# A change to a kernel

A Trainium2 kernel in Tile for eight cores. Each change is traced through the code before it is run; then its result is given, and at the end why.

## The inputs

From the reference program:

~~~python
kernel_name = 'mk_decoder_postln_d1_seqx_r4_5dc5e0'
~~~

The reference program's inputs, by name, type and shape, before any split over the cores:

~~~text
x: bfloat16 [4, 512, 256]
ctx_512: bfloat16 [4, 512, 128]
L0_attn_emb_weight: bfloat16 [32, 16]
L0_attn_qkv_w: bfloat16 [3072, 256]
L0_attn_o_w: bfloat16 [256, 1024]
L0_xattn_Wk: bfloat16 [256, 256]
L0_xattn_bk: bfloat16 [256]
L0_xattn_Wq: bfloat16 [256, 256]
L0_xattn_bq: bfloat16 [256]
L0_xattn_Wv: bfloat16 [256, 256]
L0_xattn_bv: bfloat16 [256]
L0_xattn_Wck: bfloat16 [128, 256]
L0_xattn_bck: bfloat16 [256]
L0_xattn_Wcq: bfloat16 [256, 256]
L0_xattn_bcq: bfloat16 [256]
L0_xattn_Wcv: bfloat16 [128, 256]
L0_xattn_bcv: bfloat16 [256]
L0_xattn_Wp: bfloat16 [256, 256]
L0_xattn_bp: bfloat16 [256]
L0_ffn_W1: bfloat16 [256, 64]
L0_ffn_b1: bfloat16 [64]
L0_ffn_W2: bfloat16 [64, 8]
L0_ffn_b2: bfloat16 [8]
L0_ffn_Wa: bfloat16 [8, 256, 1024]
L0_ffn_Wb: bfloat16 [8, 1024, 256]
~~~

## The kernel

This version passes the check below.

~~~python
from contextlib import nullcontext
import numpy as np
from concourse import mybir, bass
from concourse.masks import make_identity
from concourse.replica_groups import get_hbm_peer
FP = mybir.dt.float32
BF = mybir.dt.bfloat16
U32 = mybir.dt.uint32
AF = mybir.ActivationFunctionType
ALU = mybir.AluOpType
AX = mybir.AxisListType
EPS = 1e-5
FIRST = [0, 1, 2, 3, 4, 5, 6, 7, 8, 12, 16, 23, 32, 46, 64, 91]
def input_shard_spec():
    return {}
def bucket_onehot(n):
    oh = np.zeros((32, n), np.float32)
    for u in range(n):
        rel = u - 511 if n == 1024 else 511 - u
        d = sum(1 for f in FIRST if f <= abs(rel)) - 1
        oh[(16 if rel > 0 else 0) + d, u] = 1.0
    import ml_dtypes
    return oh.astype(ml_dtypes.bfloat16).view(np.uint16).view(np.float32)
def route(nc, K, pooled, psum, sbuf, first=lambda: None, second=lambda: None, early=lambda tix: None):
    PE, DVE, ACT = nc.tensor, nc.vector, nc.scalar
    ph = psum()
    for c in range(2):
        PE.matmul(ph[0:64, 0:1], K["w1f"][:, c, :], pooled[:, c:c + 1], start=c == 0, stop=c == 1)
    hb = sbuf([64, 128], FP, "hb")
    ACT.activation(hb[:], ph[0:64, 0:1].broadcast_to([64, 128]), AF.Tanh, bias=K["b1c"][:])
    first()
    pl = psum()
    PE.matmul(pl[:, 0:8], hb[:], K["w2f"][:], start=True, stop=True)
    second()
    lg = sbuf([128, 8], FP, "lg")
    DVE.tensor_tensor(lg[:], pl[:, 0:8], K["b2r"][:], ALU.add)
    top = sbuf([128, 8], FP, "top")
    DVE.max(top[:], lg[:])
    ntop = sbuf([128, 1], FP, "ntop")
    DVE.tensor_scalar(ntop[:], top[:, 0:1], -1.0, None, ALU.mult)
    tix = sbuf([128, 8], U32, "tix")
    DVE.max_index(tix[:], top[:], lg[:])
    DVE.tensor_scalar(tix[:], tix[:], 7, None, ALU.min)
    early(tix)
    tw = sbuf([128, 4], FP, "tw")
    ACT.activation(tw[:, 0:3], top[:, 0:3], AF.Exp, bias=ntop[:], accum_out=tw[:, 3:4])
    rw = sbuf([128, 1], FP, "rw")
    DVE.reciprocal(rw[:], tw[:, 3:4])
    twn = sbuf([128, 3], FP, "twn")
    DVE.tensor_scalar(twn[:], tw[:, 0:3], rw[:], None, ALU.mult)
    return tix, twn
def careful_path(tc, W, out, K):
    nc = tc.nc
    PE, DVE, ACT, POOL, SP = nc.tensor, nc.vector, nc.scalar, nc.gpsimd, nc.sync
    ident, hmask = K["ident"], K["hmask"]
    with tc.sbuf_pool(name="f1", bufs=1) as fp, tc.sbuf_pool(name="f2", bufs=1) as fw, tc.psum_pool(name="fps", bufs=2) as fps:
        def T(shape, dt, name):
            return fp.tile(shape, dt, name="f_" + name)
        def R(shape, dt, name):
            return fw.tile(shape, dt, name="g_" + name, tag="g_" + name)
        def ps(shape, dt=FP, tag="fS"):
            return fps.tile(shape, dt, name=tag, tag=tag)
        def transposed(dst, blocks):
            pt = ps([128, 128 * len(blocks)], BF, "fT")
            for i, blk in enumerate(blocks):
                PE.transpose(pt[:, 128 * i:128 * i + 128], blk, ident[:])
            DVE.tensor_copy(dst, pt[:])
        def layernorm(src, dst):
            stt, mv, rs = R([128, 6], FP, "bs"), R([128, 2], FP, "mv"), R([128, 1], FP, "rs")
            DVE.bn_stats(stt[:], src)
            DVE.bn_aggr(mv[:], stt[:])
            DVE.tensor_scalar(mv[:, 1:2], mv[:, 1:2], EPS, None, ALU.add)
            POOL.tensor_tensor(rs[:], mv[:, 1:2], K["mhalf"][:, 0:1], ALU.pow)
            DVE.tensor_scalar(dst, src, mv[:, 0:1], rs[:], ALU.subtract, ALU.mult)
        def attend(sc, v):
            mx, sm, rc = R([128, 1], FP, "mx"), R([128, 1], FP, "sm"), R([128, 1], FP, "rc")
            DVE.tensor_reduce(mx[:], sc[:], axis=AX.X, op=ALU.max)
            DVE.tensor_scalar(mx[:], mx[:], -1.0, None, ALU.mult)
            P = R([128, 512], BF, "P")
            ACT.activation(P[:], sc[:], AF.Exp, bias=mx[:], accum_out=sm[:])
            DVE.reciprocal(rc[:], sm[:])
            PT = R([128, 512], BF, "PT")
            transposed(PT[:], [P[:, 128 * t:128 * t + 128] for t in range(4)])
            n = v(0).shape[-1]
            o = ps([128, n], FP, "fO")
            for t in range(4):
                PE.matmul(o[:], PT[:, 128 * t:128 * t + 128], v(t), start=t == 0, stop=t == 3)
            return o, rc
        wT = T([128, 2, 3072], BF, "wT")
        for j in range(6):
            wn = R([128, 4, 256], BF, "wn")
            SP.dma_start(out=wn[:], in_=W["attn_qkv_w"][512 * j:512 * j + 512].rearrange("(t p) f -> p t f", p=128))
            for c in range(2):
                transposed(wT[:, c, 512 * j:512 * j + 512], [wn[:, t, 128 * c:128 * c + 128] for t in range(4)])
        own = T([128, 2, 1024], BF, "own")
        SP.dma_start(out=own[:], in_=W["attn_o_w"][:, :].rearrange("(t p) f -> p t f", p=128))
        owT = T([128, 8, 256], BF, "owT")
        for f in range(8):
            transposed(owT[:, f, :], [own[:, t, 128 * f:128 * f + 128] for t in range(2)])
        emb = T([32, 16], BF, "emb")
        SP.dma_start(out=emb[:], in_=W["attn_emb_weight"][:, :])
        ohp = T([32, 512], FP, "ohp")
        oh_full = nc.inline_tensor(bucket_onehot(1024), name="oh_full")
        SP.dma_start(out=ohp[:], in_=oh_full[:, :])
        tbl = T([16, 1024], BF, "tbl")
        for i in range(2):
            pt = ps([128, 512])
            PE.matmul(pt[0:16, :], emb[:], ohp[:].bitcast(BF)[:, 512 * i:512 * i + 512], start=True, stop=True)
            DVE.tensor_copy(tbl[:, 512 * i:512 * i + 512], pt[0:16, :])
        xw = {}
        for n in ("Wq", "Wk", "Wv", "Wcq", "Wck", "Wcv"):
            ct = 1 if n in ("Wck", "Wcv") else 2
            xw[n] = T([128, ct, 256], BF, n)
            SP.dma_start(out=xw[n][:], in_=W["xattn_" + n][:, :].rearrange("(t p) f -> p t f", p=128))
        br = T([1, 4, 256], BF, "br")
        bc = T([128, 2, 4], FP, "bc")
        for i, n in enumerate(("bq", "bk", "bcq", "bck")):
            SP.dma_start(out=br[0:1, i, :], in_=W["xattn_" + n][:].rearrange("(o f) -> o f", o=1))
        pt = ps([128, 512])
        for f in range(2):
            for i in range(4):
                PE.matmul(pt[:, 4 * f + i:4 * f + i + 1], br[0:1, i, 128 * f:128 * f + 128], K["ones_r"][:, 0:1], start=True, stop=True)
        DVE.tensor_copy(bc[:].rearrange("p a b -> p (a b)"), pt[:, 0:8])
        x, xT = T([128, 4, 256], BF, "x"), T([128, 2, 512], BF, "xT")
        ctxn, ctxT = T([128, 4, 128], BF, "ctxn"), T([128, 512], BF, "ctxT")
        QT, KT, V = T([128, 8, 512], BF, "QT"), T([128, 8, 512], BF, "KT"), T([128, 4, 1024], BF, "V")
        a, aT = T([128, 4, 1024], BF, "a"), T([128, 8, 512], BF, "aT")
        x1, x2, o = (T([128, 4, 256], BF, n) for n in ("x1", "x2", "o"))
        p2 = {n: T([128, 2, 512], BF, "p" + n) for n in ("Wq", "Wk", "Wcq", "Wck")}
        V2, VC = T([128, 4, 256], BF, "V2"), T([128, 4, 256], BF, "VC")
        y, yT = T([128, 4, 256], BF, "y"), T([128, 2, 512], BF, "yT")
        acc = T([128, 4, 256], FP, "acc")
        def widen(src, dst):
            for t in range(4):
                pt = ps([128, 256], BF, "fT")
                for c in range(2):
                    PE.transpose(pt[:, 128 * c:128 * c + 128], src[:, t, 128 * c:128 * c + 128], ident[:])
                DVE.tensor_copy(dst[:, :, 128 * t:128 * t + 128], pt[:].rearrange("p (c q) -> p c q", c=2))
        with tc.For_i(0, 4, 1) as b:
            SP.dma_start(out=x[:], in_=W["x"][bass.ds(b, 1)].rearrange("o (t p) f -> p (o t) f", p=128))
            SP.dma_start(out=ctxn[:], in_=W["ctx_512"][bass.ds(b, 1)].rearrange("o (t p) f -> p (o t) f", p=128))
            widen(x, xT)
            transposed(ctxT[:], [ctxn[:, t, :] for t in range(4)])
            for dst, base in ((QT, 0), (KT, 1024)):
                for p in range(8):
                    pt = ps([128, 512])
                    for c in range(2):
                        PE.matmul(pt[:], wT[:, c, base + 128 * p:base + 128 * p + 128], xT[:, c, :], start=c == 0, stop=c == 1)
                    DVE.tensor_copy(dst[:, p, :], pt[:])
            for t in range(4):
                for i in range(2):
                    pt = ps([128, 512])
                    for c in range(2):
                        PE.matmul(pt[:], xT[:, c, 128 * t:128 * t + 128], wT[:, c, 2048 + 512 * i:2560 + 512 * i], start=c == 0, stop=c == 1)
                    DVE.tensor_copy(V[:, t, 512 * i:512 * i + 512], pt[:])
            for h in range(16):
                B = R([128, 896], BF, "B")
                s = tbl[h:h + 1, 127:1023]
                SP.dma_start(out=B[:], in_=bass.AP(s.tensor, s.offset, [list(s.ap[0]), [-1, 128], [1, 896]]))
                r = 64 * (h % 2)
                for q in range(4):
                    S = ps([128, 512])
                    PE.matmul(S[:], QT[r:r + 64, h // 2, 128 * q:128 * q + 128], KT[r:r + 64, h // 2, :], start=True, stop=True)
                    sc = R([128, 512], FP, "sc")
                    DVE.scalar_tensor_tensor(sc[:], S[:], 0.125, B[:, 384 - 128 * q:896 - 128 * q], ALU.mult, ALU.add)
                    po, rc = attend(sc, lambda t: V[:, t, 64 * h:64 * h + 64])
                    DVE.tensor_scalar(a[:, q, 64 * h:64 * h + 64], po[:], rc[:], None, ALU.mult)
            for q in range(4):
                pt = ps([128, 1024], BF, "fT")
                for f in range(8):
                    PE.transpose(pt[:, 128 * f:128 * f + 128], a[:, q, 128 * f:128 * f + 128], ident[:])
                DVE.tensor_copy(aT[:, :, 128 * q:128 * q + 128], pt[:].rearrange("p (f q) -> p f q", f=8))
            for q in range(4):
                po = ps([128, 256])
                PE.matmul(po[:], ident[:], x[:, q, :], start=True, stop=False)
                for f in range(8):
                    PE.matmul(po[:], aT[:, f, 128 * q:128 * q + 128], owT[:, f, :], start=False, stop=f == 7)
                layernorm(po[:], x1[:, q, :])
            widen(x1, xT)
            for i, n in enumerate(("Wq", "Wk", "Wcq", "Wck")):
                for f in range(2):
                    pt = ps([128, 512])
                    if n == "Wck":
                        PE.matmul(pt[:], xw[n][:, 0, 128 * f:128 * f + 128], ctxT[:], start=True, stop=True)
                    else:
                        for c in range(2):
                            PE.matmul(pt[:], xw[n][:, c, 128 * f:128 * f + 128], xT[:, c, :], start=c == 0, stop=c == 1)
                    DVE.tensor_scalar(p2[n][:, f, :], pt[:], bc[:, f, i:i + 1], None, ALU.add)
            for t in range(4):
                pt = ps([128, 512])
                for c in range(2):
                    PE.matmul(pt[:, 0:256], xT[:, c, 128 * t:128 * t + 128], xw["Wv"][:, c, :], start=c == 0, stop=c == 1)
                PE.matmul(pt[:, 256:512], ctxT[:, 128 * t:128 * t + 128], xw["Wcv"][:, 0, :], start=True, stop=True)
                DVE.tensor_copy(V2[:, t, :], pt[:, 0:256])
                DVE.tensor_copy(VC[:, t, :], pt[:, 256:512])
            for h in range(16):
                f = h // 8
                km, kc = R([128, 512], BF, "km"), R([128, 512], BF, "kc")
                DVE.tensor_scalar(km[:], p2["Wk"][:, f, :], hmask[:, h % 8:h % 8 + 1], None, ALU.mult)
                DVE.tensor_scalar(kc[:], p2["Wck"][:, f, :], hmask[:, h % 8:h % 8 + 1], None, ALU.mult)
                for q in range(4):
                    dst = y[:, q, 16 * h:16 * h + 16]
                    for self_, qn, key, val in ((True, "Wq", km, V2), (False, "Wcq", kc, VC)):
                        S = ps([128, 512])
                        PE.matmul(S[:], p2[qn][:, f, 128 * q:128 * q + 128], key[:], start=True, stop=True)
                        sc = R([128, 512], FP, "sc")
                        DVE.tensor_scalar(sc[:], S[:], 0.25, None, ALU.mult)
                        if self_:
                            POOL.affine_select(out=sc[:], in_=sc[:], pattern=[[-1, 512]], compare_op=ALU.is_ge, fill=-1e38, base=128 * q, channel_multiplier=1)
                        po, rc = attend(sc, lambda t: val[:, t, 16 * h:16 * h + 16])
                        if self_:
                            ys = R([128, 16], FP, "ys")
                            DVE.tensor_scalar(ys[:], po[:], rc[:], None, ALU.mult)
                        else:
                            DVE.scalar_tensor_tensor(dst, po[:], rc[:], ys[:], ALU.mult, ALU.add)
            widen(y, yT)
            for q in range(4):
                po = ps([128, 256])
                PE.matmul(po[:], ident[:], x1[:, q, :], start=True, stop=False)
                PE.matmul(po[:], K["ones_r"][:, 0:128], K["crow"][:], start=False, stop=False)
                for c in range(2):
                    PE.matmul(po[:], yT[:, c, 128 * q:128 * q + 128], K["wpn"][:, c, :], start=False, stop=c == 1)
                layernorm(po[:], x2[:, q, :])
            widen(x2, xT)
            pr = ps([128, 512])
            for c in range(2):
                for t in range(4):
                    PE.matmul(pr[:, c:c + 1], x2[:, t, 128 * c:128 * c + 128], K["mcol"][:], start=t == 0, stop=t == 3)
            pooled = R([128, 2], FP, "pooled")
            DVE.tensor_copy(pooled[:], pr[:, 0:2])
            tix, twn = route(nc, K, pooled, lambda: ps([128, 512]), lambda s, d, n: R(s, d, n))
            for t in range(4):
                DVE.tensor_scalar(acc[:, t, :], x2[:, t, :], 2.0, None, ALU.mult)
            for z in range(3):
                r = DVE.value_load(tix[0:1, z:z + 1], min_val=0, max_val=7)
                za, zb = R([128, 2, 1024], BF, "za"), R([128, 8, 256], BF, "zb")
                DVE.tensor_copy(za[:].rearrange("p c f -> p (c f)"), K["wa"][:, bass.ds(r, 1)].rearrange("p o c f -> p (o c f)"))
                DVE.tensor_scalar(zb[:].rearrange("p c f -> p (c f)"), K["wb"][:, bass.ds(r, 1)].rearrange("p o c f -> p (o c f)"), twn[:, z:z + 1], None, ALU.mult)
                hT = R([128, 8, 512], BF, "hT")
                for f in range(8):
                    pt = ps([128, 512])
                    for c in range(2):
                        PE.matmul(pt[:], za[:, c, 128 * f:128 * f + 128], xT[:, c, :], start=c == 0, stop=c == 1)
                    ACT.activation(hT[:, f, :], pt[:], AF.Gelu_apprx_tanh)
                for q in range(4):
                    po = ps([128, 256])
                    for f in range(8):
                        PE.matmul(po[:], hT[:, f, 128 * q:128 * q + 128], zb[:, f, :], start=f == 0, stop=f == 7)
                    DVE.tensor_tensor(acc[:, q, :], acc[:, q, :], po[:], ALU.add)
            for q in range(4):
                layernorm(acc[:, q, :], o[:, q, :])
            SP.dma_start(out=out[bass.ds(b, 1)].rearrange("o (t p) f -> p (o t) f", p=128), in_=o[:])
def kernel(tc, ins, outs):
    nc = tc.nc
    out = outs[0]
    W = {k[3:] if k.startswith("L0_") else k: v for k, v in ins.items()}
    PE, DVE, ACT, POOL, SP = nc.tensor, nc.vector, nc.scalar, nc.gpsimd, nc.sync
    K = {}
    with tc.sbuf_pool(name="k", bufs=1) as kp:
        flag = kp.tile([1, 1], U32, name="flag")
        fast_path(tc, W, out, K, kp, flag)
        bad = nc.values_load(flag[:], min_val=0, max_val=1024)
        with tc.If(bad > 0):
            careful_path(tc, W, out, K)
KEEP = ("wa", "wb", "ident", "hmask", "ones_r", "ones_f", "mcol", "mhalf", "crow", "wpn", "w1f", "w2f", "b1c", "b2r")
def fast_path(tc, W, out, K, kp, flag):
    nc = tc.nc
    PE, DVE, ACT, POOL, SP = nc.tensor, nc.vector, nc.scalar, nc.gpsimd, nc.sync
    with tc.sbuf_pool(name="c", bufs=1) as cp, tc.sbuf_pool(name="w", bufs=4) as wp, tc.sbuf_pool(name="P", bufs=6) as pP, \
            tc.psum_pool(name="pS", bufs=2) as pS, tc.psum_pool(name="pO", bufs=2) as pO, \
            tc.psum_pool(name="pM", bufs=2) as pM, tc.manual_schedule(engines={mybir.EngineType.Activation, mybir.EngineType.Pool, mybir.EngineType.SP}):
        def T(shape, dt, name, tag=None):
            t = (kp if name in KEEP else cp).tile(shape, dt, name=name, tag=tag or name)
            if name in KEEP:
                K[name] = t
            return t
        def psM(shape, dt=FP):
            return pM.tile(shape, dt, name="m", tag="m")
        def psS():
            return pS.tile([128, 2, 512], FP, name="S", tag="S")
        ohp = T([32, 384], FP, "ohp")
        oh_dram = nc.inline_tensor(bucket_onehot(768), name="oh_dram")
        POOL.dma_start(out=ohp[:], in_=oh_dram[:, :])
        ohb = ohp[:].bitcast(BF)
        emb16 = T([32, 16], BF, "emb16")
        POOL.dma_start(out=emb16[:], in_=W["attn_emb_weight"][:, :])
        spid = SP.partition_id()
        b, hf = spid // 2, spid % 2
        apid = ACT.partition_id()
        ahf = apid % 2
        wnat = []
        for sec in range(3):
            t = T([128, 4, 256], BF, f"wnat{sec}")
            ACT.dma_start(out=t[:], in_=W["attn_qkv_w"][bass.ds(ahf * 512 + sec * 1024, 512)].rearrange("(t p) f -> p t f", p=128))
            wnat.append(t)
        xsb = T([128, 4, 256], BF, "xsb")
        SP.dma_start(out=xsb[:], in_=W["x"][bass.ds(b, 1)].rearrange("o (t p) f -> p (o t) f", p=128))
        ohb = ohp[:].bitcast(BF)
        junk = T([128, 512], BF, "junk")
        DVE.memset(junk[:], 0.0)
        dpid = DVE.partition_id()
        dhf = dpid % 2
        doh = 1 - dhf
        emb = T([32, 8], BF, "emb")
        DVE.tensor_copy(emb[:], emb16[:, bass.ds(dhf * 8, 8)])
        jp = pO.tile([128, 512], FP, name="O", tag="O")
        def warm(n):
            for _ in range(n):
                PE.matmul(jp[:], junk[:, 0:128], junk[:], start=True, stop=True)
        warm(8)
        ident = T([128, 128], BF, "ident")
        make_identity(nc, ident[:])
        dcol = T([32, 128], BF, "dcol")
        POOL.tensor_tensor(dcol[:], ohb[:, 0:1].broadcast_to([32, 128]), ohb[:, 767:768].broadcast_to([32, 128]), ALU.subtract)
        V1 = T([128, 4, 8, 65], BF, "V1")
        POOL.memset(V1[:, :, :, 64:65], 1.0)
        ones_r = T([1, 512], BF, "ones_r")
        POOL.memset(ones_r[:], 1.0)
        ident2 = T([128, 128], BF, "ident2")
        ones_f = T([1, 128], FP, "ones_f")
        mcol = T([128, 1], BF, "mcol")
        epsc = T([128, 2], FP, "epsc")
        mhalf = T([128, 2], FP, "mhalf")
        tri = T([128, 128], BF, "tri")
        hmask = T([128, 8], FP, "hmask")
        def late_consts():
            POOL.memset(epsc[:], EPS)
            POOL.memset(mhalf[:], -0.5)
            POOL.memset(mcol[:], 1.0 / 512)
            POOL.memset(ones_f[:], 1.0)
            POOL.memset(tri[:], 1.0)
            POOL.affine_select(out=tri[:], in_=tri[:], pattern=[[1, 128]], compare_op=ALU.is_ge, fill=0.0, base=0, channel_multiplier=-1)
            POOL.memset(hmask[:], 1.0)
            POOL.affine_select(out=hmask[:], in_=hmask[:], pattern=[[-16, 8]], compare_op=ALU.is_ge, fill=0.0, base=0, channel_multiplier=1)
            POOL.affine_select(out=hmask[:], in_=hmask[:], pattern=[[16, 8]], compare_op=ALU.is_ge, fill=0.0, base=15, channel_multiplier=-1)
            POOL.tensor_scalar(ident2[:], ident[:], 2.0, None, ALU.mult)
        xT = T([128, 2, 512], BF, "xT")
        def evac(eng, dst, src):
            if eng is ACT:
                ACT.copy(dst, src)
            else:
                DVE.tensor_copy(dst, src)
        def transposes(blocks, ps=psM):
            pt = ps([128, len(blocks) * 128], BF)
            for i, blk in enumerate(blocks):
                PE.transpose(pt[:, 128 * i:128 * i + 128], blk, ident[:])
            return pt
        def psO(shape, dt=FP):
            return pO.tile(shape, dt, name="O", tag="O")
        def transpose_into(dst, blocks, eng, ps=psM):
            pt = transposes(blocks, ps)
            evac(eng, dst, pt[:])
        wT = [T([128, 2, 512], BF, f"wT{sec}") for sec in range(3)]
        def wtrans(sec, eng, ps=psM):
            pt = transposes([wnat[sec][:, i, c * 128:c * 128 + 128] for c in range(2) for i in range(4)], ps)
            v = pt[:].rearrange("p (c f) -> p c f", c=2)
            for w in ((slice(0, 128), slice(128, 512)) if sec < 2 else (slice(0, 512),)):
                evac(eng, wT[sec][:, :, w], v[:, :, w])
        QT = [T([128, 512], BF, f"QT{p}") for p in range(4)]
        KT = [T([128, 512], BF, f"KT{p}") for p in range(4)]
        def proj_one(dst, w, p, eng):
            pt = psM([128, 512])
            for c in range(2):
                PE.matmul(pt[:], w[:, c, p * 128:p * 128 + 128], xT[:, c, :], start=c == 0, stop=c == 1)
            evac(eng, dst[:], pt[:])
        def proj_q(p, eng=DVE):
            proj_one(QT[p], wT[0], p, eng)
        def proj_k(p, eng=DVE):
            proj_one(KT[p], wT[1], p, eng)
        def proj_v(t, eng=DVE):
            pt = psM([128, 512])
            for c in range(2):
                PE.matmul(pt[:], xT[:, c, t * 128:t * 128 + 128], wT[2][:, c, :], start=c == 0, stop=c == 1)
            evac(eng, V1[:, t, :, 0:64], pt[:].rearrange("p (h d) -> p h d", d=64))
        st = psS()
        for i in range(2):
            PE.matmul(st[0:8, i, 0:384], emb[:], ohb[:, 384 * i:384 * i + 384], start=True, stop=True)
        PE.matmul(st[:, 0, 384:392], dcol[:], emb[:], start=True, stop=True)
        nfar = T([8, 1], FP, "nfar")
        DVE.tensor_scalar(nfar[:], st[0:8, 1, 383:384], -1.0, None, ALU.mult)
        tbl = T([8, 2, 384], BF, "tbl")
        ACT.activation(tbl[:], st[0:8, :, 0:384], AF.Exp, bias=nfar[:])
        cfar = T([128, 2, 8], FP, "cfar")
        for i in range(2):
            ACT.activation(cfar[:, i, :], st[:, 0, 384:392], AF.Exp, scale=1.0 - 2 * i)
        E = T([128, 8, 640], BF, "E")
        tflat = tbl[:].rearrange("p a b -> p (a b)")
        for h in range(8):
            sl = tflat[h:h + 1, 127:767]
            SP.dma_start(out=E[:, h, :], in_=bass.AP(sl.tensor, sl.offset, [list(sl.ap[0]), [-1, 128], [1, 640]]))
        transpose_into(xT[:].rearrange("p a b -> p (a b)"), [xsb[:, t, c * 128:c * 128 + 128] for c in range(2) for t in range(4)], DVE)
        warm(2)
        wtrans(0, DVE)
        warm(1)
        wtrans(1, ACT, psO)
        warm(1)
        proj_q(0, DVE)
        proj_k(0, ACT)
        wtrans(2, DVE, psO)
        V1c = T([128, 2, 8, 65], BF, "V1c")
        E2 = T([128, 8, 96], BF, "E2")
        def far_right(p):
            for h in (2 * p, 2 * p + 1):
                POOL.tensor_scalar(V1c[:, :, h, :], V1[:, 2:4, h, :], cfar[:, 0, h:h + 1], None, ALU.mult)
                POOL.tensor_scalar(E2[:, h, :], E[:, h, 288:384], cfar[:, 1, h:h + 1], None, ALU.mult)
        xo = T([128, 2, 256], BF, "xo")
        for q in range(2):
            SP.dma_start(out=xo[:, q, :], in_=W["x"][bass.ds(b, 1), bass.ds(hf * 128 + 256 * q, 128)].rearrange("o p f -> p (o f)"))
        ctxn = T([128, 4, 128], BF, "ctxn")
        SP.dma_start(out=ctxn[:], in_=W["ctx_512"][bass.ds(b, 1)].rearrange("o (t p) f -> p (o t) f", p=128))
        xw = {}
        for n in ("Wck", "Wcv"):
            xw[n] = T([128, 1, 128], BF, n)
            SP.dma_start(out=xw[n][:, 0, 0:128], in_=W["xattn_" + n][:, bass.ds(hf * 128, 128)])
        for n in ("Wq", "Wk", "Wv", "Wcq"):
            xw[n] = T([128, 2, 128], BF, n)
            SP.dma_start(out=xw[n][:, :, 0:128], in_=W["xattn_" + n][:, bass.ds(hf * 128, 128)].rearrange("(t p) f -> p t f", p=128))
        brow = T([1, 4, 128], BF, "brow")
        for i, n in enumerate(("bq", "bk", "bcq", "bck")):
            SP.dma_start(out=brow[0:1, i, 0:128], in_=W["xattn_" + n][bass.ds(hf * 128, 128)].rearrange("(o f) -> o f", o=1))
        bvr = T([1, 2, 256], BF, "bvr")
        for i, n in enumerate(("bv", "bcv")):
            SP.dma_start(out=bvr[0:1, i, :], in_=W["xattn_" + n][:].rearrange("(o f) -> o f", o=1))
        ow = T([128, 2, 2, 512], BF, "ow")
        for i in range(2):
            half = hf if i == 0 else 1 - hf
            SP.dma_start(out=ow[:, i, :, :], in_=W["attn_o_w"][:, bass.ds(half * 512, 512)].rearrange("(t p) f -> p t f", p=128))
        wpn = T([128, 2, 256], BF, "wpn")
        SP.dma_start(out=wpn[:], in_=W["xattn_Wp"][:, :].rearrange("(t p) f -> p t f", p=128))
        wpj = T([128, 2, 256], BF, "wpj")
        for i in range(2):
            half = hf if i == 0 else 1 - hf
            SP.dma_start(out=wpj[:, i, :], in_=W["xattn_Wp"][bass.ds(half * 128, 128)])
        bp = T([1, 256], BF, "bp")
        SP.dma_start(out=bp[:], in_=W["xattn_bp"][:].rearrange("(o f) -> o f", o=1))
        w1b = T([128, 2, 64], BF, "w1b")
        SP.dma_start(out=w1b[:], in_=W["ffn_W1"][:, :].rearrange("(t p) f -> p t f", p=128))
        w2b = T([64, 8], BF, "w2b")
        SP.dma_start(out=w2b[:], in_=W["ffn_W2"][:, :])
        b12 = T([1, 72], BF, "b12")
        SP.dma_start(out=b12[:, 0:64], in_=W["ffn_b1"][:].rearrange("(o f) -> o f", o=1))
        SP.dma_start(out=b12[:, 64:72], in_=W["ffn_b2"][:].rearrange("(o f) -> o f", o=1))
        w1f = T([128, 2, 64], FP, "w1f")
        w2f = T([64, 8], FP, "w2f")
        def pad_weights():
            POOL.tensor_copy(w1f[:], w1b[:])
            POOL.tensor_copy(w2f[:], w2b[:])
        wa = T([128, 8, 2, 1024], BF, "wa")
        wb = T([128, 8, 8, 256], BF, "wb")
        pieces = []
        for z in range(8):
            for c in range(2):
                pieces.append((wa[:, z, c], W["ffn_Wa"][z, 128 * c:128 * c + 128]))
            for c in range(2):
                pieces.append((wb[:, z, 4 * c:4 * c + 4], W["ffn_Wb"][z, 512 * c:512 * c + 512].rearrange("(t p) f -> p t f", p=128)))
        sync_dep = mybir.DependencyInfo(mybir.DependencyClass.Sync, mybir.DependencyReason.DATA)
        def load_piece(after):
            if pieces:
                d, src = pieces.pop(0)
                i = SP.dma_start(out=d, in_=src)
                tc.add_manual_dep(i.ins, after.ins.name, sync_dep, reason="pace")
        rec = T([128, 96], FP, "rec")
        aT = [[[T([128, 2, 128], BF, f"aT{o}{q}{g}") for g in range(2)] for q in range(2)] for o in range(3)]
        yT = [[T([128, 128], BF, f"yT{o}{q}") for q in range(2)] for o in range(3)]
        xsnd = [T([128, 2, 128], BF, f"xsnd{q}") for q in range(2)]
        xoth = [T([128, 2, 128], BF, f"xoth{q}") for q in range(2)]
        pown = T([128, 2], FP, "pown")
        poth = T([128, 2], FP, "poth")
        omine = [T([128, 256], BF, f"omine{q}") for q in range(2)]
        oall = [T([128, 8, 256], BF, f"oall{q}") for q in range(2)]
        okm = T([128, 2], BF, "okm")
        okall = T([128, 8, 2], BF, "okall")
        shared = [t[:] for q in range(2) for t in aT[1][q]] + [t[:] for t in yT[1] + xoth + oall] + [poth[:], okall[:]]
        x1 = T([128, 2, 256], BF, "x1")
        x1T = T([128, 2, 512], BF, "x1T", "wnat1")
        x2 = T([128, 2, 256], BF, "x2")
        x2T = T([128, 2, 256], BF, "x2T")
        owT = T([128, 8, 256], BF, "owT")
        with tc.collective(replica_groups=[list(range(8))], shared_outs=shared, sems=12) as cc:
            def psend(dst, src, sem):
                for arm in tc.SwitchCoreId([mybir.EngineType.Pool], n=128):
                    info = get_hbm_peer(arm.pa)
                    cc.remote_dma(dst, src, remote_sem=sem, pid=info.peer_pid, routing_id=info.peer_routing_id, dma_engine_mask=info.peer_dma_mask)
                cc.wait_inc(sem, 16, acquire=[dst])
            class Tile1:
                def __init__(self, qh, p, j):
                    self.qh, self.p, self.j = qh, p, j
                    self.plain = p == 0
                def S(self):
                    qh, p, j = self.qh, self.p, self.j
                    self.s = psS()
                    for s in range(2):
                        kt = 2 * j + 1 - s
                        for i in range(2):
                            PE.matmul(self.s[:, i, 256 * s:256 * s + 256], KT[p][64 * i:64 * i + 64, kt * 128:kt * 128 + 128],
                                      QT[p][64 * i:64 * i + 64, qh * 256:qh * 256 + 256], start=True, stop=True)
                def X(self):
                    self.P = pP.tile([128, 2, 512], BF, name="P", tag="P")
                    return ACT.activation(self.P[:], self.s[:], AF.Exp, scale=0.125)
                def M(self):
                    qh, p, j, P = self.qh, self.p, self.j, self.P
                    c0 = qh * 256 - 128 * (2 * j + 1) + 384
                    if qh == 1 and j == 0:
                        v = P[:, :, 0:96]
                        DVE.tensor_tensor(v, v, E[:, 2 * p:2 * p + 2, c0:c0 + 96], ALU.mult)
                    elif qh == 0 and j == 1 and not self.plain:
                        v = P[:, :, 416:512]
                        DVE.tensor_tensor(v, v, E2[:, 2 * p:2 * p + 2, :], ALU.mult)
                    else:
                        e = E[:, 2 * p:2 * p + 2, c0:c0 + 256]
                        e = bass.AP(e.tensor, e.offset, [list(e.ap[0]), list(e.ap[1]), [128, 2], [1, 256]])
                        v = P[:].rearrange("p i (s f) -> p i s f", s=2)
                        DVE.tensor_tensor(v, v, e, ALU.mult)
                def PV(self):
                    qh, p, j, P = self.qh, self.p, self.j, self.P
                    if j == 0:
                        self_po = pO.tile([128, 512], FP, name="O", tag="O")
                        po_l1[0] = (self_po[:, 0:260].rearrange("p (t i d) -> p t i d", t=2, i=2), self_po[:, 384:512].bitcast(BF))
                    po = po_l1[0][0]
                    for s in range(2):
                        kt = 2 * j + 1 - s
                        v = V1c[:, kt - 2] if qh == 0 and j == 1 and not self.plain else V1[:, kt]
                        for i in range(2):
                            for qt in range(2):
                                PE.matmul(po[:, qt, i, :], P[:, i, 256 * s + 128 * qt:256 * s + 128 * qt + 128], v[:, 2 * p + i, :],
                                          start=(j == 0 and s == 0 and i == 0 and qt == 0), stop=(j == 1 and s == 1 and i == 1 and qt == 1), skip_group_check=True)
                def end0(self):
                    if self.j == 0:
                        return
                    po, self.tr = po_l1[0]
                    o = (self.qh * 4 + self.p) * 4
                    rv = rec[:, o:o + 4].rearrange("p (t i) -> p t i", t=2)
                    DVE.reciprocal(rv, po[:, :, :, 64])
                    self.a = wp.tile([128, 2, 2, 64], BF, name="a", tag="a")
                    DVE.tensor_tensor(self.a[:], po[:, :, :, 0:64], rv.unsqueeze(3).broadcast_to([128, 2, 2, 64]), ALU.mult)
                def end1(self):
                    if self.j == 0:
                        return
                    qh, p = self.qh, self.p
                    pt = self.tr
                    for t in range(2):
                        PE.transpose(pt[:, 128 * t:128 * t + 128], self.a[:, t].rearrange("p i d -> p (i d)"), ident[:])
                    g = p // 2
                    DVE.tensor_copy(aT[2][qh][g][:, p % 2, :], pt[:, bass.ds(doh * 128, 128)])
                    DVE.tensor_copy(aT[0][qh][g][:, p % 2, :], pt[:, bass.ds(dhf * 128, 128)])
                    if p % 2:
                        psend(aT[1][qh][g][:], aT[2][qh][g][:], cc.sems[qh * 2 + g])
            po_l1 = [None]
            def ln_a(po):
                stt = wp.tile([128, 6], FP, name="bs", tag="bs")
                mv = wp.tile([128, 2], FP, name="mv", tag="mv")
                rs = wp.tile([128, 1], FP, name="rs", tag="rs")
                DVE.bn_stats(stt[:], po[:, 0:256])
                DVE.bn_aggr(mv[:], stt[:])
                DVE.tensor_scalar(mv[:, 1:2], mv[:, 1:2], EPS, None, ALU.add)
                POOL.tensor_tensor(rs[:], mv[:, 1:2], mhalf[:, 0:1], ALU.pow)
                return po, mv, rs
            def ln_b(st, dst):
                po, mv, rs = st
                DVE.tensor_scalar(dst, po[:, 0:256], mv[:, 0:1], rs[:], ALU.subtract, ALU.mult)
            held = {}
            def l1_out_a(qh):
                po = psM([128, 512])
                PE.matmul(po[:, 0:256], ident[:], xo[:, qh, :], start=True, stop=False)
                for o in range(2):
                    for f in range(4):
                        PE.matmul(po[:, 0:256], aT[o][qh][f // 2][:, f % 2, :], owT[:, o * 4 + f, :], start=False, stop=(o == 1 and f == 3))
                held[1, qh] = ln_a(po)
            def l1_out_b(qh):
                ln_b(held[1, qh], x1[:, qh, :])
            def l1_out_c(qh):
                pt = transposes([x1[:, qh, c * 128:c * 128 + 128] for c in range(2)])
                DVE.tensor_copy(xsnd[qh][:].rearrange("p c t -> p (c t)"), pt[:])
                psend(xoth[qh][:], xsnd[qh][:], cc.sems[6 + qh])
                DVE.tensor_copy(x1T[:, :, bass.ds(dhf * 128 + 256 * qh, 128)], xsnd[qh][:])
            def l1_out_d(qh):
                DVE.tensor_copy(x1T[:, :, bass.ds(doh * 128 + 256 * qh, 128)], xoth[qh][:])
            def owt(half, eng=DVE):
                transpose_into(owT[:, 4 * half:4 * half + 4, :].rearrange("p a b -> p (a b)"),
                               [ow[:, half, c, i * 128:i * 128 + 128] for i in range(4) for c in range(2)], eng)
            ctxT = T([128, 512], BF, "ctxT")
            QT2 = [T([128, 256], BF, f"QT2{q}") for q in range(2)]
            QC2 = [T([128, 256], BF, f"QC2{q}") for q in range(2)]
            KT2 = [T([128, 256], BF, f"KT2{q}") for q in range(2)]
            KC2 = T([128, 512], BF, "KC2")
            KM2 = [T([128, 8, 256], BF, f"KM2{q}") for q in range(2)]
            KCM = T([128, 8, 512], BF, "KCM")
            V2 = T([128, 4, 8, 17], BF, "V2")
            VC2 = T([128, 4, 8, 17], BF, "VC2")
            POOL.memset(V2[:, :, :, 16:17], 1.0)
            POOL.memset(VC2[:, :, :, 16:17], 1.0)
            bcol = T([128, 4], FP, "bcol")
            crow = T([1, 256], BF, "crow")
            b1c = T([64, 1], FP, "b1c")
            b2r = T([128, 8], FP, "b2r")
            def router_bias():
                pt = psM([128, 512])
                PE.matmul(pt[0:64, 0:1], b12[:, 0:64], ones_r[:, 0:1], start=True, stop=True)
                PE.matmul(pt[:, 8:16], ones_r[:, 0:128], b12[:, 64:72], start=True, stop=True)
                DVE.tensor_copy(b1c[:], pt[0:64, 0:1])
                DVE.tensor_copy(b2r[:], pt[:, 8:16])
            def ctx_t():
                transpose_into(ctxT[:], [ctxn[:, t, :] for t in range(4)], DVE)
            bvc = T([128, 2], BF, "bvc")
            def ctx_bias():
                pt = psM([128, 512])
                for i in range(4):
                    PE.matmul(pt[:, i:i + 1], brow[0:1, i, :], ones_r[:, 0:1], start=True, stop=True)
                for c in range(2):
                    for i in range(2):
                        PE.matmul(pt[:, 8 + c:9 + c], bvr[0:1, i, 128 * c:128 * c + 128], ones_r[:, 0:1], start=i == 0, stop=i == 1)
                DVE.tensor_copy(bcol[:], pt[:, 0:4])
                DVE.tensor_copy(bvc[:], pt[:, 8:10])
            def ctx_crow():
                pc = psM([128, 512])
                for c in range(2):
                    PE.matmul(pc[0:1, 0:256], bvc[:, c:c + 1], wpn[:, c, :], start=c == 0, stop=False)
                PE.matmul(pc[0:1, 0:256], ones_r[:, 0:1], bp[:], start=False, stop=True)
                DVE.tensor_copy(crow[:], pc[0:1, 0:256])
            def ctx_k():
                pt = psM([128, 512])
                PE.matmul(pt[:], xw["Wck"][:, 0, :], ctxT[:], start=True, stop=True)
                DVE.tensor_scalar(KC2[:], pt[:], bcol[:, 3:4], None, ALU.add)
            def mask_k(dst, src, g):
                for h in range(4 * g, 4 * g + 4):
                    DVE.tensor_scalar(dst[:, h, :], src[:], hmask[:, h:h + 1], None, ALU.mult)
            def ctx_v():
                pt = psM([128, 4, 128])
                for t in range(4):
                    PE.matmul(pt[:, t, :], ctxT[:, t * 128:t * 128 + 128], xw["Wcv"][:, 0, :], start=True, stop=True)
                DVE.tensor_copy(VC2[:, :, :, 0:16], pt[:].rearrange("p t (h d) -> p t h d", d=16))
            def proj2(qh, n, eng=DVE):
                q0 = qh * 256
                bi, dst = {"Wcq": (2, QC2), "Wq": (0, QT2), "Wk": (1, KT2)}[n]
                pt = psM([128, 512])
                for c in range(2):
                    PE.matmul(pt[:, 0:256], xw[n][:, c, :], x1T[:, c, q0:q0 + 256], start=c == 0, stop=c == 1)
                if eng is ACT:
                    x = ACT.activation(dst[qh][:], pt[:, 0:256], AF.Identity, bias=bcol[:, bi:bi + 1])
                    for _ in range(3 if n == "Wq" else 2):
                        load_piece(x)
                else:
                    DVE.tensor_scalar(dst[qh][:], pt[:, 0:256], bcol[:, bi:bi + 1], None, ALU.add)
            def proj2_v(qh):
                q0 = qh * 256
                pt = psM([128, 2, 128])
                for t in range(2):
                    for c in range(2):
                        PE.matmul(pt[:, t, :], x1T[:, c, q0 + t * 128:q0 + t * 128 + 128], xw["Wv"][:, c, :], start=c == 0, stop=c == 1)
                DVE.tensor_copy(V2[:, 2 * qh:2 * qh + 2, :, 0:16], pt[:].rearrange("p t (h d) -> p t h d", d=16))
            po_l2 = [None]
            ysb = [wp.tile([128, 2, 2, 4, 16], BF, name="ysb", tag="ysb") for _ in range(2)]
            class Tile2:
                def __init__(self, n, qh, g, kind, blocks, masked, first, last):
                    self.qh, self.g, self.kind, self.blocks, self.masked, self.first, self.last = qh, g, kind, blocks, masked, first, last
                    self.n = blocks[-1][3] + blocks[-1][2] - blocks[-1][1]
                def S(self):
                    qh, g = self.qh, self.g
                    self.s = psS()[:].rearrange("p b (i f) -> p (b i) f", i=2)[:, :, 0:self.n]
                    for (kt, ql, qu, c0) in self.blocks:
                        for i in range(4):
                            h = 4 * g + i
                            if self.kind == "s":
                                lh = KM2[kt // 2][:, h, (kt % 2) * 128:(kt % 2) * 128 + 128]
                                rh = QT2[qh][:, ql:qu]
                            else:
                                lh = KCM[:, h, kt * 128:kt * 128 + 128]
                                rh = QC2[qh][:, ql:qu]
                            PE.matmul(self.s[:, i, c0:c0 + qu - ql], lh, rh, start=True, stop=True)
                def X(self):
                    self.P = pP.tile([128, 4, 256], BF, name="P", tag="P")
                    return ACT.activation(self.P[:, :, 0:self.n], self.s, AF.Exp, scale=0.25)
                def M(self):
                    if self.masked:
                        v = self.P[:].rearrange("p i (s f) -> p i s f", s=2)
                        DVE.tensor_tensor(v, v, tri[:].unsqueeze(1).unsqueeze(1).broadcast_to([128, 4, 2, 128]), ALU.mult)
                def PV(self):
                    if self.first:
                        po_l2[0] = pO.tile([128, 2, 4, 2, 17], FP, name="O", tag="O")
                    po = po_l2[0]
                    todo = [(kt, i, qt, c0 + qt * 128 - ql) for (kt, ql, qu, c0) in self.blocks for i in range(4) for qt in range(ql // 128, qu // 128)]
                    for n, (kt, i, qt, c) in enumerate(todo):
                        PE.matmul(po[:, qt, i, 0 if self.kind == "s" else 1, :], self.P[:, i, c:c + 128],
                                  (V2 if self.kind == "s" else VC2)[:, kt, 4 * self.g + i, :], start=self.first and n == 0,
                                  stop=self.last and n == len(todo) - 1, skip_group_check=True)
                def end0(self):
                    if not self.last:
                        return
                    po = po_l2[0]
                    o = 32 + (self.qh * 2 + self.g) * 16
                    rv = rec[:, o:o + 16].rearrange("p (a b c) -> p a b c", a=2, b=4)
                    DVE.reciprocal(rv, po[:, :, :, :, 16])
                    yy = wp.tile([128, 2, 4, 2, 16], BF, name="yy", tag="yy")
                    DVE.tensor_tensor(yy[:], po[:, :, :, :, 0:16], rv.unsqueeze(4).broadcast_to([128, 2, 4, 2, 16]), ALU.mult)
                    DVE.tensor_tensor(ysb[self.qh][:, :, self.g], yy[:, :, :, 0], yy[:, :, :, 1], ALU.add)
                def end1(self):
                    if not self.last or self.g == 0:
                        return
                    qh = self.qh
                    pt = transposes([ysb[qh][:, t].rearrange("p g h d -> p (g h d)") for t in range(2)])
                    DVE.tensor_copy(yT[2][qh][:], pt[:, bass.ds(doh * 128, 128)])
                    DVE.tensor_copy(yT[0][qh][:], pt[:, bass.ds(dhf * 128, 128)])
                    psend(yT[1][qh][:], yT[2][qh][:], cc.sems[4 + qh])
            def l2_out_a(qh):
                po = psM([128, 512])
                PE.matmul(po[:, 0:256], ident[:], x1[:, qh, :], start=True, stop=False)
                PE.matmul(po[:, 0:256], ones_r[:, 0:128], crow[:], start=False, stop=False)
                for o in range(2):
                    PE.matmul(po[:, 0:256], yT[o][qh][:], wpj[:, o, :], start=False, stop=o == 1)
                held[2, qh] = ln_a(po)
            def l2_out_b(qh):
                ln_b(held[2, qh], x2[:, qh, :])
            def l2_out_c(qh):
                pt = transposes([x2[:, qh, c * 128:c * 128 + 128] for c in range(2)])
                DVE.tensor_copy(x2T[:, :, qh * 128:qh * 128 + 128], pt[:].rearrange("p (c t) -> p c t", c=2))
            tiles = [Tile1(qh, p, j) for qh in range(2) for p in range(4) for j in range(2)]
            for qh in range(2):
                for g in range(2):
                    k = 2 * qh
                    unit = [("s", [(k, 0, 128, 0), (k + 1, 128, 256, 128)], True), ("s", [(k, 128, 256, 0)], False)]
                    unit += [("s", [(t, 0, 256, 0)], False) for t in range(k)]
                    unit += [("c", [(t, 0, 256, 0)], False) for t in range(4)]
                    for n, (kind, blocks, masked) in enumerate(unit):
                        tiles.append(Tile2(len(tiles), qh, g, kind, blocks, masked, n == 0, n == len(unit) - 1))
            N = len(tiles)
            fill = {n: [] for n in range(N + 4)}
            def at(n, f, *a):
                fill[n].append(lambda: f(*a))
            at(0, proj_q, 1, DVE)
            at(0, proj_k, 1, DVE)
            at(0, proj_v, 0, ACT)
            at(0, proj_v, 1, DVE)
            at(1, proj_v, 2, ACT)
            at(1, proj_v, 3, DVE)
            at(2, lambda: [far_right(p) for p in range(1, 4)])
            at(1, proj_q, 2, ACT)
            at(2, proj_k, 2, DVE)
            at(3, proj_q, 3, ACT)
            at(4, proj_k, 3, DVE)
            at(9, owt, 0, DVE)
            at(10, owt, 1, DVE)
            at(9, ctx_bias)
            at(10, ctx_t)
            at(11, l1_out_a, 0)
            at(12, l1_out_b, 0)
            at(12, l1_out_c, 0)
            at(12, ctx_k)
            at(14, l1_out_d, 0)
            at(15, proj2, 0, "Wk", ACT)
            at(15, mask_k, KM2[0], KT2[0], 0)
            at(15, proj2, 0, "Wq", ACT)
            at(16, proj2_v, 0)
            at(17, ctx_v)
            at(17, mask_k, KM2[0], KT2[0], 1)
            at(17, ctx_crow)
            at(18, mask_k, KCM, KC2, 1)
            at(19, pad_weights)
            at(30, router_bias)
            at(18, l1_out_a, 1)
            at(19, l1_out_b, 1)
            at(20, l1_out_c, 1)
            at(22, l1_out_d, 1)
            at(23, proj2, 1, "Wk")
            at(24, mask_k, KM2[1], KT2[1], 0)
            at(25, proj2, 1, "Wq")
            at(26, proj2_v, 1)
            at(26, proj2, 1, "Wcq")
            at(27, mask_k, KM2[1], KT2[1], 1)
            at(32, l2_out_a, 0)
            at(34, l2_out_b, 0)
            at(35, l2_out_c, 0)
            late_consts()
            tiles[0].S()
            for n in range(N + 3):
                if n + 1 < N and n != 15:
                    with tc.high_priority(offset=60):
                        tiles[n + 1].S()
                if n < N:
                    x = tiles[n].X()
                    if n < 4 or n > 17 and not 21 < n < 25:
                        load_piece(x)
                if n == 15:
                    tiles[14].PV()
                    tiles[14].end0()
                    tiles[15].M()
                    for f in fill[n]:
                        f()
                    with tc.high_priority():
                        tiles[16].S()
                    mask_k(KCM, KC2, 0)
                    proj2(0, "Wcq")
                    tiles[13].end1()
                    tiles[15].PV()
                    tiles[15].end0()
                elif n == 16:
                    tiles[16].M()
                    tiles[15].end1()
                    for f in fill[n]:
                        f()
                else:
                    with tc.high_priority() if n == 9 else nullcontext():
                        if 2 <= n <= N + 1 and n != 17:
                            tiles[n - 2].end1()
                    for f in fill[n]:
                        f()
                    with tc.high_priority() if n == 8 else nullcontext():
                        if 1 <= n <= N:
                            tiles[n - 1].PV()
                            tiles[n - 1].end0()
                    with tc.high_priority() if n == 7 else nullcontext():
                        if n < N:
                            tiles[n].M()
            tail = tc.manual_schedule(engines={mybir.EngineType.DVE, mybir.EngineType.PE})
            tail.__enter__()
            wps = psS()
            def warm2(n):
                for _ in range(n):
                    PE.matmul(wps[:, 0, 0:128], junk[:, 0:128], junk[:, 0:128], start=True, stop=True)
            l2_out_a(1)
            warm2(21)
            l2_out_b(1)
            pr = psM([128, 512])
            for c in range(2):
                for t in range(2):
                    PE.matmul(pr[:, c:c + 1], x2[:, t, c * 128:c * 128 + 128], mcol[:], start=t == 0, stop=t == 1)
            DVE.tensor_copy(pown[:], pr[:, 0:2])
            psend(poth[:], pown[:], cc.sems[8])
            acc, waz, wbz, rz = [], [], [], []
            def second():
                for t in range(2):
                    acc.append(pO.tile([128, 512], FP, name="O", tag="O"))
                    PE.matmul(acc[t][:, 0:256], ident2[:], x2[:, t, :], start=True, stop=False)
                warm2(18)
            def early(tix):
                for z in range(3):
                    r = DVE.value_load(tix[0:1, z:z + 1], min_val=0, max_val=7)
                    ta = T([128, 2, 1024], BF, f"waz{z}", ("ow", "V1", "E")[z])
                    for i in range(2 if z == 0 else 1):
                        w = slice(512 * i, 512 * i + 512) if z == 0 else slice(0, 1024)
                        DVE.tensor_copy(ta[:, :, w], wa[:, bass.ds(r, 1), :, w].rearrange("p o c f -> p (o c) f"))
                    waz.append(ta)
                    rz.append(r)
            l2_out_c(1)
            warm2(10)
            pool_T = T([128, 2], FP, "poolT")
            DVE.tensor_tensor(pool_T[:], pown[:], poth[:], ALU.add)
            tix, twn = route(nc, K, pool_T, lambda: psM([128, 512]), T, lambda: warm2(6), second, early)
            for z in range(3):
                tb = T([128, 8, 256], BF, f"wbz{z}", ("owT", "wbz1", "wbz2")[z])
                DVE.tensor_scalar(tb[:].rearrange("p c f -> p (c f)"), wb[:, bass.ds(rz[z], 1)].rearrange("p o c f -> p (o c f)"), twn[:, z:z + 1], None, ALU.mult)
                wbz.append(tb)
            hts = []
            ups = {}
            def up(n, t=None):
                z, fh = n // 2, n % 2
                if t != 1:
                    ups[n] = psS(), pP.tile([128, 4, 256], BF, name="P", tag="P")
                    hts.append(ups[n][1])
                S, hT = ups[n]
                lo, hi = (0, 256) if t is None else (128 * t, 128 * t + 128)
                for k in range(4):
                    f = fh * 4 + k
                    for c in range(2):
                        PE.matmul(S[:, k // 2, (k % 2) * 256 + lo:(k % 2) * 256 + hi], waz[z][:, c, f * 128:f * 128 + 128], x2T[:, c, lo:hi], start=c == 0, stop=c == 1)
                ACT.activation(hT[:, :, lo:hi], S[:].rearrange("p a (b f) -> p (a b) f", b=2)[:, :, lo:hi], AF.Gelu_apprx_tanh)
            def down(n, t):
                for k in range(4):
                    PE.matmul(acc[t][:, 0:256], hts[n][:, k, t * 128:t * 128 + 128], wbz[n // 2][:, (n % 2) * 4 + k, :], start=False, stop=(n == 5 and k == 3))
            def finish(t):
                ln_b(ln_a(acc[t]), omine[t][:])
                cc.remote_dma_broadcast_einops(oall[t][:], omine[t][:], remote_sem=cc.sems[10 + t], repeat="R p f -> S p R f")
                cc.wait_inc(cc.sems[10 + t], 16, acquire=[oall[t][:]])
            def store(t):
                for h in range(2):
                    SP.dma_start(out=out[:, :, :].rearrange("b (q h p) f -> q h p b f", q=2, p=128)[t, h],
                                 in_=oall[t][:].rearrange("p (b h) f -> h p b f", h=2)[h])
            for n in range(4):
                up(n)
            up(4, 0)
            up(5, 0)
            okone = T([128, 1], BF, "okone")
            POOL.memset(okone[:], 1.0)
            ok1 = T([128, 96], FP, "ok1")
            ok2 = T([128, 96], FP, "ok2")
            POOL.tensor_scalar(ok1[:], rec[:], 1e-30, None, ALU.is_ge)
            POOL.tensor_scalar(ok2[:], rec[:], 1e30, None, ALU.is_le)
            POOL.tensor_tensor(ok1[:], ok1[:], ok2[:], ALU.mult)
            okr = T([128, 1], FP, "okr")
            DVE.tensor_reduce(okr[:], ok1[:], axis=AX.X, op=ALU.min)
            DVE.tensor_copy(okm[:], okr[:].broadcast_to([128, 2]))
            cc.remote_dma_broadcast_einops(okall[:], okm[:], remote_sem=cc.sems[9], repeat="R p f -> S p R f")
            cc.wait_inc(cc.sems[9], 16, acquire=[okall[:]])
            for n in range(4):
                down(n, 0)
            okc = T([128, 1], BF, "okc")
            with nc.allow_low_precision("flags are 0 or 1"):
                DVE.tensor_reduce(okc[:], okall[:].rearrange("p r f -> p (r f)"), axis=AX.X, op=ALU.min)
            pk = psM([128, 512])
            PE.matmul(pk[0:1, 0:1], okc[:], okone[:], start=True, stop=True)
            DVE.tensor_scalar(flag[:], pk[0:1, 0:1], -1.0, 128.0, ALU.mult, ALU.add)
            for n in range(4, 6):
                down(n, 0)
            up(4, 1)
            up(5, 1)
            finish(0)
            for n in range(6):
                down(n, 1)
            finish(1)
            store(0)
            store(1)
            tail.__exit__(None, None, None)
~~~

## The check

Each version is built for the chip and then run in the instruction-level simulator with its race detector on. The run must end, and the outputs must be finite and agree with the reference within bounds. A version can fail by a data race, a semaphore race, a deadlock, NaN or inf, wrong values, a read of memory that it has not written, or a refusal by the build. The simulator fills memory that was never written with NaN and refuses most reads of bytes that still belong to an earlier tile. Tile gives a tile its slot at its first write; tiles of one tag take their slots in the order in which the code first writes them, while other ready work may be reordered; a deadlock over slots is found when the kernel is built. The race detector takes semaphore waits and drains, with what follows from them, as order. Queue order serves between TensorE's matmuls and transposes, except in the row-tile case below; on another engine it does not order a compute instruction's write after an earlier compute instruction's read, whatever the distance. It also counts as data races, when nothing orders them, two engines on one PSUM bank and 32-partition quadrant, reads included; two matmuls from different row tiles of one tiling mode into one bank and quadrant; and two Pool instructions in which different Q7 cores both read or both write the same 16 partitions, the cores being counted from each operand's start partition. A wait on an engine's compute instruction covers its earlier compute instructions. Most reads of SBUF or PSUM bytes last written under another tensor's name are refused, padding included.

## Change 1, to the kernel above

~~~diff
--- before.py
+++ after.py
@@ -552,8 +552,7 @@
                 rs = wp.tile([128, 1], FP, name="rs", tag="rs")
                 DVE.bn_stats(stt[:], po[:, 0:256])
                 DVE.bn_aggr(mv[:], stt[:])
-                DVE.tensor_scalar(mv[:, 1:2], mv[:, 1:2], EPS, None, ALU.add)
-                POOL.tensor_tensor(rs[:], mv[:, 1:2], mhalf[:, 0:1], ALU.pow)
+                POOL.scalar_tensor_tensor(rs[:], mv[:, 1:2], EPS, mhalf[:, 0:1], ALU.add, ALU.pow)
                 return po, mv, rs
             def ln_b(st, dst):
                 po, mv, rs = st
~~~

### Trace

1. The diff has one hunk, in `ln_a` of `fast_path`. It drops the VectorE line `DVE.tensor_scalar(mv[:, 1:2], mv[:, 1:2], EPS, None, ALU.add)` and the Pool `tensor_tensor` pow. It adds `POOL.scalar_tensor_tensor(rs[:], mv[:, 1:2], EPS, mhalf[:, 0:1], ALU.add, ALU.pow)`. The buffers are `mv` and `rs` (tags "mv" and "rs", pool `w`, 4 slots) and `mhalf` (pool `k`). No PSUM bank, explicit semaphore, shape or index is altered.

2. Is the argument order right? The kernel already has `DVE.scalar_tensor_tensor(sc[:], S[:], 0.125, B[...], ALU.mult, ALU.add)`: out, first tensor, scalar, second tensor, two ops. The new call matches it and computes (var + EPS) pow -0.5. Before, the sum was rounded to fp32 in `mv` and then raised. With var = 1 both give about 0.999995; with var = 0 both give about 316. The values agree.

3. Who writes the operands? `DVE.bn_aggr(mv[:], stt[:])` writes both columns of `mv`, so column 1 is the variance. `POOL.memset(mhalf[:], -0.5)` stands in `late_consts()`, called before the tile loop. The first `ln_a` comes from `at(11, l1_out_a, 0)`, so `mhalf` is written long before. EPS is an immediate. Nothing unwritten is read.

4. Does anything depend on the removed in-place add? `ln_b` reads `mv[:, 0:1]` (the mean) and `rs[:]`. Column 1 has no reader besides the new line. `careful_path` has its own `layernorm`, which keeps its add.

5. Which waits left with the removed instruction? It ordered bn_aggr -> add -> Pool. The Pool read now depends on `bn_aggr` directly, across engines, and the dependency tracker places that semaphore wait. `ln_b`'s read of `rs` waits on Pool as before. Is a Pool neighbour racing? `rs`, `mv` and `mhalf` all start at partition 0, so core k takes partitions 16k to 16k+15 of each one. The earlier `mhalf` memset uses the same core assignment.

6. Slots: `ln_a` runs six times (`l1_out_a` 0 and 1, `l2_out_a` 0 and 1, `finish` 0 and 1). Calls 1 to 4 fill the four slots of "mv" and "rs". Call 5 needs slot 0, freed once `l1_out_b(0)` has read it at step 12. Call 6 needs slot 1, freed by `l1_out_b(1)` at step 19. The first-write order of bs, mv, rs stays the same. No cycle arises, in the manually ordered tail either: `finish(0)` emits bn_stats, bn_aggr, Pool, then `ln_b`.

7. Pool memory access: `po` is in PSUM, but in `ln_a` and `ln_b` only VectorE's instructions touch it. The new instruction has only SBUF operands, all fp32 and [128, 1]. The rule that GpSimd cannot reach PSUM is kept, as the Trainium skill's PSUM page states it.

8. Is the instruction legal on Pool? Pool compute instructions found elsewhere are `tensor_tensor` (pow, subtract, mult), `tensor_scalar` with an immediate or a pointer, `tensor_copy`, `memset` and `affine_select`. Both printed `scalar_tensor_tensor` uses are on VectorE. The Trainium skill names that instruction only among VectorE checks, and lists no Pool form; it does not say whether Pool takes it, or takes pow as its second op. The printed code hints at a restriction: `mhalf`, a constant tile of -0.5, exists just to feed pow as a `tensor_tensor` operand, although a two-op `tensor_scalar` with EPS and -0.5 would be shorter. That shape is consistent with pow being taken only in that Pool form, but proves nothing. The question stays open on the printed lines.

9. Weighing: order, slots, first writes and values all hold. The riskiest new access is Pool's direct read of `mv[:, 1:2]` after `bn_aggr`, and the tracked dependency on the `mv` tile closes it. The one remaining danger is a refusal at build of `scalar_tensor_tensor` with pow on Pool, which would come before any run. No printed line or stated rule forbids it, and SBUF-only fp32 operands satisfy the rules that are stated. The forecast is a narrow pass, with a build refusal as the clear alternative.

Verdict before the run: it passes the check (chance of passing: 52 in 100).

### Result

The version was refused by the build.

~~~text
ValueError: I-960: Engine Pool is invalid for TensorScalarPtr instruction. Must be DVE. A scalar_tensor_tensor runs only on the Vector engine (DVE), and the compiler refuses the program. Use nc.vector.scalar_tensor_tensor
~~~

## Trying a fix

The build refuses with I-960: a scalar_tensor_tensor, which it calls TensorScalarPtr, runs only on DVE, and this one names engine Pool. The only such line is the one that change 1 put into `ln_a`, `POOL.scalar_tensor_tensor(rs[:], mv[:, 1:2], EPS, mhalf[:, 0:1], ALU.add, ALU.pow)`; the two in `careful_path` are on DVE. Step 8 left this question open. A repair that keeps the change's aim has to keep the EPS addition off VectorE and `mv` unaltered, in forms that Pool takes. Moving the whole call to DVE would rest on pow there, which no printed line shows. Pool's `tensor_tensor` with pow is printed in `layernorm`, and `epsc` already holds EPS, so Pool can add it into `rs` and raise `rs` in place.

~~~diff
--- before.py
+++ after.py
@@ -553,5 +553,6 @@
                 DVE.bn_stats(stt[:], po[:, 0:256])
                 DVE.bn_aggr(mv[:], stt[:])
-                POOL.scalar_tensor_tensor(rs[:], mv[:, 1:2], EPS, mhalf[:, 0:1], ALU.add, ALU.pow)
+                POOL.tensor_tensor(rs[:], mv[:, 1:2], epsc[:, 0:1], ALU.add)
+                POOL.tensor_tensor(rs[:], rs[:], mhalf[:, 0:1], ALU.pow)
                 return po, mv, rs
             def ln_b(st, dst):
~~~

Both instructions are plain Pool `tensor_tensor` calls on fp32 [128, 1] SBUF operands. `late_consts` writes `epsc` before the first `ln_a`, and the tile adds no space. The new risk is the write and in-place update of `rs` by two Pool instructions; all operands start at partition 0, so each core keeps its partitions, and Tile tracks the dependency, as it does for `ok1`. A second fault hidden by the build refusal seems unlikely. Chance of passing: 92 in 100.

The patched version passed the check.

The run confirms that the refusal is gone and that two Pool `tensor_tensor` calls, the EPS add into `rs` and the pow in place, build and keep the outputs within bounds; the patched version was not run on a chip. The patch cures the fault and leaves `mv` unaltered. It gives up the single fused instruction. Whether pow builds on DVE stays untested.

## Why change 1 failed

The rule that decides the case is the builder's: a `scalar_tensor_tensor` may be issued on the Vector engine only, whatever its operands, order or values are. It comes from the message. The Trainium skill's Vector engine page names the instruction among those whose SBUF start partitions the compiler back end compares. Before the change, `ln_a` was protected because it used two forms that build: a `tensor_scalar` on VectorE for the add, and a `tensor_tensor` on Pool for the power.

On a chip. The build refuses this version, so no program exists and nothing reaches a chip.

The trace in hindsight. Step 8 reached the right place and left it open: "The question stays open on the printed lines." Step 9 then leaned to a pass with "No printed line or stated rule forbids it", treating the lack of a prohibition as permission. The printed code gave evidence the other way, short of proof: the other `scalar_tensor_tensor` calls, in `careful_path`, are on `DVE`, and the passing `ln_a` splits the add and the power over two engines although one call would be shorter.

Step 8's list of Pool's compute instructions is right: Pool's `tensor_scalar` uses are mult, is_ge and is_le, and its `tensor_tensor` uses are subtract, pow and mult.

Of the deciding steps, 2, 3 and 6 hold. The failing version never ran, but the patched version computes the same value from the same inputs, with the same six calls over four slots, and it passed.

To carry over. When an edit moves a fused operation to another engine, look for a printed use of that same instruction on that engine; here `scalar_tensor_tensor` had uses only on the Vector engine, and the build accepts it nowhere else.
